# A change to a kernel

A Trainium2 kernel in raw Bass. Each change is traced through the code before it is run; then its result is given, and at the end why.

## The inputs

From the reference program:

~~~python
kernel_name = 'mk_xattn_seq_d4_seqx_r8_eb9bf3'
~~~

The reference program's inputs, by name, type and shape:

~~~text
x: float32 [8, 100, 256]
ctx_1024: float32 [8, 1444, 128]
pos_1xS: int32 [1, 100]
mask_BxS2_bk0: bool [8, 1444]
mask_BxS_ik0: int32 [8, 100]
L0_xattn_ln_q_g: float32 [256]
L0_xattn_ln_q_b: float32 [256]
L0_xattn_Wq: float32 [256, 1024]
L0_xattn_Wkv: float32 [128, 2048]
L0_xattn_Wo: float32 [1024, 256]
L0_xattn_attn_gate: float32 [1]
L0_xattn_ln_ff_g: float32 [256]
L0_xattn_ln_ff_b: float32 [256]
L0_xattn_W1: float32 [256, 1024]
L0_xattn_W2: float32 [1024, 256]
L0_xattn_ff_gate: float32 [1]
L1_xattn_ln_in_w: float32 [256]
L1_xattn_ln_post_attn_w: float32 [256]
L1_xattn_ln_post_cross_w: float32 [256]
L1_xattn_v_qkv: float32 [256, 768]
L1_xattn_l_qkv: float32 [256, 768]
L1_xattn_v_dense: float32 [256, 256]
L1_xattn_l_dense: float32 [256, 256]
L1_xattn_cq_w: float32 [256, 128]
L1_xattn_ckv_w: float32 [128, 256]
L1_xattn_cdense_w: float32 [128, 256]
L1_xattn_v_gate: float32 [256, 688]
L1_xattn_v_up: float32 [256, 688]
L1_xattn_v_down: float32 [688, 256]
L1_xattn_l_gate: float32 [256, 688]
L1_xattn_l_up: float32 [256, 688]
L1_xattn_l_down: float32 [688, 256]
L2_xattn_W_mem: float32 [256, 128]
L2_xattn_W_gate: float32 [256, 512]
L2_xattn_b_gate: float32 [256]
L2_xattn_norm_w: float32 [256]
L3_xattn_W_mem: float32 [256, 128]
L3_xattn_W_gate: float32 [256, 512]
L3_xattn_b_gate: float32 [256]
L3_xattn_norm_w: float32 [256]
~~~

## The kernel

This version passes the check below. Parts that the changes do not touch are left out, as marked.

~~~python
import numpy as np
import concourse.bass as bass
from concourse import mybir
from contextlib import ExitStack
FP32 = mybir.dt.float32
FP32R = mybir.dt.float32r
U8 = mybir.dt.uint8
I32 = mybir.dt.int32
ALU = mybir.AluOpType
ACT = mybir.ActivationFunctionType
AX = mybir.AxisListType
P = 128
B, S, D = 8, 100, 256
T = B * S
HALF = T // 2
C = D // P
SK, DM = 1444, 128
# ... lines 18 to 25 left out
CHUNKS = 12
# ... lines 27 to 34 left out
WIDE = dict(groups=[[128] * 4, [128] * 3, [128] * 3, [128, 128, 64]],
            q_pieces=[(0, 3), (3, 6), (6, 8), (8, 11), (11, 14), (14, 16)],
            tiles=[[c] for c in range(CHUNKS)], ring=3, item_slots=8, c_slot=3, rb_slot=8)
NARROW = dict(groups=[[S]], q_pieces=[(0, 1)],
              tiles=[[0, 1, 2, 3], [4, 5, 6, 7], [8, 9], [10, 11]], ring=2, item_slots=3, c_slot=1, rb_slot=3)
ATTS = [dict(WIDE, kind=0, c_pieces=2), dict(WIDE, kind=1, c_pieces=1),
# ... lines 41 to 44 left out
def batch_counts(a):
    nu = sum(len(g) for g in a["groups"])
    ng, nt, nq = len(a["groups"]), len(a["tiles"]), len(a["q_pieces"])
    return dict(raw_t=16, raw_n=32, raw_m=16 if a["kind"] == 0 else 0, q_in=16,
                t_hi=1, n_hi=1, t_lo=1, n_lo=1, bias=1 if a["kind"] == 0 else 0,
                qbd=1 if a["kind"] == 1 else 0, q_mm=nq, q_hi=nq, q_lo=nq,
# ... lines 51 to 53 left out
COUNTS = [batch_counts(a) for a in ATTS]
STARTED_BY = dict(sync=["raw_t", "raw_n", "raw_m", "q_in"],
                  vector=["t_hi", "n_hi", "bias", "q_lo", "s_neg", "nmax", "rden", "pt_lo", "o_ev"],
                  gpsimd=["t_lo", "n_lo", "qbd", "diag"],
                  scalar=["q_hi", "p_exp", "pt_hi", "rb_sb", "c_ev"],
                  tensor=["q_mm", "s_mm", "t_mm", "pv_mm", "rb_mm", "c_mm"])
def build_layers(nc, ins, out):
    ctx = ExitStack()
    with ctx:
# ... lines 63 to 68 left out
        wide = sb("wide", [P, 7, SK])
        work = sb("work", [P, 9160])
# ... lines 71 to 74 left out
        nhi = sb("nhi", [P, 2, CHUNKS, DM], FP32R)
        nlo = sb("nlo", [P, 2, CHUNKS, DM], FP32R)
# ... lines 77 to 87 left out
        vm = sb("vm", [P, T])
        cossin = sb("cossin", [P, 2, S])
        late = sb("late", [P, SK // 4])
        tgate = sb("tgate", [P, 2])
        negmin3 = sb("negmin3", [P, 7, 3])
        negmax = sb("negmax", [P, 7])
        den = sb("den", [P, 7])
        rdn = sb("rdn", [P, 7])
        ps = ctx.enter_context(nc.psum_tensor("ps", [P, 8, 512], FP32))
        mask_u8 = late[:, :].bitcast(U8)
        rot = late[:, 0:P]
        causal = late[0:S, P:P + S]
        raw = work[:, 0:1536]
        outT = work[:, 1536:3136]
        bias = work[:, 3136:6024].rearrange("p (j k) -> p j k", j=2)
# ... lines 103 to 108 stand in the diff
        rstd = work[:, 7936:8736]
        vtok = work[0:S, 6336:8384].rearrange("p (b d) -> p b d", b=B)
        wflat = wide[:, :, :].rearrange("p u k -> p (u k)")
        wq = wflat[:, 0:2048].rearrange("p (c n) -> p c n", c=C)
        wo = wflat[:, 0:2048].rearrange("p (c n) -> p c n", c=8)
        w1 = wflat[:, 2048:4096].rearrange("p (c n) -> p c n", c=C)
        w2 = wflat[:, 4096:6144].rearrange("p (c n) -> p c n", c=8)
        wqkv = wflat[:, 6144:9216].rearrange("p (e c n) -> p e c n", e=2, c=C)
        wcq = wflat[:, 9216:9472].rearrange("p (c n) -> p c n", c=C)
        wdn1 = wflat[:, 0:1024].rearrange("p (e c n) -> p e c n", e=2, c=C)
        kbd = wflat[:, 1024:4224].rearrange("p (j h q) -> p j h q", j=2, h=HEADS)
        sself = wflat[0:S, 4224:5824].rearrange("p (h q) -> p h q", h=HEADS)
        wgu = wflat[:, 0:5504].rearrange("p (g e c n) -> p g e c n", g=2, e=2, c=C)
        wdown = wflat[:, 5504:8576].rearrange("p (e c n) -> p e c n", e=2, c=FC1)
        gsilu = wflat[:, 8576:9376].rearrange("p (j t) -> p j t", j=2)
# ... lines 124 to 138 left out
        ctok = big[0:S, 7 * T + 512:7 * T + 768]
        cq = big[:, 0:T]
        cT = big[:, T:2 * T]
        qbd1 = big[:, 4 * T:6 * T]
        hexp = big[:, 0:12 * HALF].rearrange("p (e c t) -> p e c t", e=2, c=FC1)
        mc = big[:, 0:2 * T].rearrange("p (c t) -> p c t", c=C)
        gate = big[:, 2 * T:4 * T].rearrange("p (c t) -> p c t", c=C)
        ctxT = xn
        rotated = work[:, 4736:5536].rearrange("p (j t) -> p j t", j=2)
        postab = rbc[0:S, 0, 0:2 * P]
        pos_i = rbc[:, 0, 256:356].bitcast(I32)
        pos_f = rbc[:, 1, 100:200]
        pos_neg = rbc[:, 1, 200:300]
        onehot = rbc[0:S, 1, 0:S]
        tt_i = big[:, 0:T].bitcast(I32)
# ... lines 154 to 159 stand in the diff
        passed = {n: sem(f"passed_{n}") for n in ("loads", "scores")}
        load_consts = sem("load_consts")
        load_x = sem("load_x")
        load_w0 = sem("load_w0")
        load_wo = sem("load_wo")
        load_w12 = sem("load_w12")
        load_qkv = sem("load_qkv")
        load_w1att = sem("load_w1att")
        load_d1 = sem("load_d1")
        load_rot = sem("load_rot")
        load_cd = sem("load_cd")
        load_gu = sem("load_gu")
        load_down = sem("load_down")
        load_w23 = sem("load_w23")
        consts = sem("consts")
# ... lines 175 to 180 left out
        norm_ok = sem("norm_ok")
        gates_ok = sem("gates_ok")
        DENSE = ["q0", "o0", "f1", "f2", "qk", "rt", "vt", "d1", "cq", "cd", "gu", "dn", "g2", "g3"]
        mm = {n: sem(f"{n}_mm") for n in DENSE}
        ev = {n: sem(f"{n}_ev") for n in DENSE}
# ... lines 186 to 215 left out
        base = [{n: LEAD + B * sum(COUNTS[m][n] for m in range(l)) for n in A} for l in range(5)]
# ... lines 217 to 221 left out
        def wait(eng, l, name, i, j, k=0):
            eng.wait_ge(A[name], at(l, name, i, j, k))
        def carry_wait(eng, name):
            eng.sem_inc(passed[name], 1)
        def next_batch(i, j):
            return i, j + 1
        def plan(a, k, nxt):
            groups = a["groups"]
            last = k == len(groups) - 1
            ng = 0 if last else k + 1
            items = [("s", ng, u, j) for u in range(len(groups[ng])) for j in range(3)] if nxt or not last else []
            q_items = [("q", x) for x in range(len(a["q_pieces"]))] if nxt else []
            if last and len(groups) == 1:
                items = q_items + items
            elif k == len(groups) - 2:
# ... lines 237 to 239 left out
        def unit_index(a, g, u):
            return sum(len(x) for x in a["groups"][:g]) + u
        def unit_col(a, g, u):
            return sum(sum(x) for x in a["groups"][:g]) + sum(a["groups"][g][:u])
        def slot_of(a, g, u, j):
            odd = (g if len(a["groups"]) > 1 else j) % 2
# ... lines 246 to 250 left out
            return next(x + 1 for x in range(len(a["q_pieces"])) if q_cols(a, x)[1] >= min(col, q_cols(a, len(a["q_pieces"]) - 1)[1]))
        def s_cols(a):
            return P if a["kind"] < 2 else S
        block = ctx.enter_context(nc.Block())
        @block.sync
        def _(sp):
            for n in STARTED_BY["sync"]:
                sp.sem_inc(A[n], LEAD)
            sp.dma_start(x[:, :, :], ins["xT"]).then_inc(load_x, 16)
            for dst, src in [(vec[:, :], ins["vec"]), (ident[:, :], ins["ident"]),
                             (hmask8[:, :], ins["hmask8"]), (hmask16[:, :], ins["hmask16"]),
                             (tgate[:, :], ins["gates"].partition_broadcast(P)),
                             (postab, ins["postab"]), (pos_i, ins["pos"].partition_broadcast(P)),
                             (tt_i, ins["tt"].partition_broadcast(P))]:
                sp.dma_start(dst, src).then_inc(load_consts, 16)
# ... lines 266 to 280 stand in the diff
                            wait(sp, l, "q_mm", i, j - 1, 0)
                        carry_wait(sp, "loads")
                        if l == 0:
                            sp.dma_start(qb[:, j, :].rearrange("p (c t) -> p c t", c=8),
                                         big8[:, :, bass.ds(b * S, S)]).then_inc(A["q_in"], 16)
                        elif l == 1:
                            sp.dma_start(qb[:, j, 0:S], cq[:, bass.ds(b * S, S)]).then_inc(A["q_in"], 16)
                        else:
                            sp.dma_start(qb[:, j, 0:2 * S].rearrange("p (c t) -> p c t", c=C),
                                         x[:, :, bass.ds(b * S, S)]).then_inc(A["q_in"], 16)
                        if l == 0:
                            wait(sp, l, "bias", i, j - 1, 1)
# ... lines 293 to 308 stand in the diff
            sp.dma_start(w2, ins["w2"]).then_inc(load_w12, 16)
            for e in range(2):
                sp.dma_start(wqkv[:, e, :, :], ins["qkv"][e]).then_inc(load_qkv, 16)
            sp.dma_start(wcq, ins["wcq"]).then_inc(load_qkv, 16)
            sp.wait_ge(A["bias"], done(0, "bias"))
            sp.dma_start(rot, ins["rot"]).then_inc(load_rot, 16)
            sp.dma_start(causal, ins["causal"]).then_inc(load_rot, 16)
            sp.wait_ge(A["c_mm"], done(0, "c_mm"))
            sp.dma_start(wck, ins["wck"]).then_inc(load_w1att, 16)
            sp.dma_start(wcv, ins["wcv"]).then_inc(load_w1att, 16)
            sp.wait_ge(mm["o0"], 4)
            for e in range(2):
                sp.dma_start(wdn1[:, e, :, :], ins["dense1"][e]).then_inc(load_d1, 16)
            sp.wait_ge(rope, 16)
            sp.wait_ge(ev["vt"], 8)
            with sp.Fori(0, B // 2) as i:
                for j in range(2):
                    b = sp.snap(i * 2 + j)
                    sp.wait_ge(sa_ctt, i * 2 + (LEAD + j - 1))
                    carry_wait(sp, "loads")
# ... lines 329 to 336 stand in the diff
                for e in range(2):
                    sp.dma_start(wgu[:, g, e, :, :], ins["gu"][g, e]).then_inc(load_gu, 16)
            for e in range(2):
                sp.dma_start(wdown[:, e, 0:FC1 - 1, :], ins["down"][e, 0:(FC1 - 1) * P, :]
                             .rearrange("(c p) n -> p c n", p=P)).then_inc(load_down, 16)
                sp.dma_start(wdown[0:FF1 % P, e, FC1 - 1, :], ins["down"][e, (FC1 - 1) * P:FF1, :])\
                  .then_inc(load_down, 16)
            for l in (2, 3):
                if l == 2:
                    sp.wait_ge(mm["cd"], 4)
                else:
                    sp.wait_ge(mm["g2"], 4)
# ... lines 349 to 359 stand in the diff
        @block.tensor
        def _(pe):
            for n in STARTED_BY["tensor"]:
                pe.sem_inc(A[n], LEAD)
            pe.sem_inc(sa_ctt, LEAD)
            def bank(t, m):
                return ps[:, 4 * t + m % 4, 0:HALF]
            def half(ap, t):
                return ap[:, t * HALF:(t + 1) * HALF]
            def norm(n, centre):
                if centre:
                    for t in range(2):
                        if n == 0:
                            pe.wait_ge(load_x, 16)
                            pe.wait_ge(consts, 1)
                        else:
                            pe.wait_ge(ev["o0"], 2 * t + 2)
# ... lines 377 to 384 left out
            def dense(name, tiles, operands, ready):
                for t in range(2):
                    ready(t)
                    for m in range(tiles):
                        if m >= 4:
                            pe.wait_ge(ev[name], t * tiles + m - 3)
# ... lines 391 to 395 left out
            def attention(l):
                a = ATTS[l]
                groups, tiles, ring = a["groups"], a["tiles"], a["ring"]
                nu = sum(len(g) for g in groups)
                nq, nt, ngr = len(a["q_pieces"]), len(tiles), len(groups)
                def q_piece(i, j, xq):
# ... lines 402 to 409 left out
                    elif xq == 0:
# ... lines 411 to 419 left out
                    elif l == 1:
# ... lines 421 to 425 left out
                    last.then_inc(A["q_mm"], 1)
                def s_piece(i, j, g, u, jj):
# ... lines 428 to 433 left out
                    if n == 0:
                        wait(pe, l, "t_lo", i, j, 1)
# ... lines 436 to 447 left out
                def t_tile(i, j, k, c):
                    tt = k * nt + c
                    if c == 0:
                        wait(pe, l, "p_exp", i, j, unit_index(a, k, len(groups[k]) - 1) + 1)
# ... lines 452 to 454 left out
                    for ch in tiles[c]:
                        kr, ks = chunk_rows(ch), chunk_start(ch)
                        for u, rows in enumerate(groups[k]):
                            src = wide[0:rows, slot_of(a, k, u, j), ks:ks + kr]
# ... lines 459 to 461 left out
                def pv_tile(i, j, k, c):
                    p = j % 2
                    tt = k * nt + c
                    if c == 0:
                        wait(pe, l, "n_lo", i, j, 1)
                        wait(pe, l, "o_ev", i, j, k)
                    wait(pe, l, "pt_lo", i, j, tt + 1)
                    w = sum(groups[k])
                    for n, ch in enumerate(tiles[c]):
                        kr = chunk_rows(ch)
                        for r, (lh, rh) in enumerate([(nhi, pthi), (nhi, ptlo), (nlo, pthi)]):
                            last = pe.matmul(ps[:, 6, 0:w], lh[0:kr, p, ch, :],
                                             rh[0:kr, tt % ring, n * w:(n + 1) * w],
                                             start=ch == 0 and r == 0, stop=ch == CHUNKS - 1 and r == 2)
                    last.then_inc(A["pv_mm"], 1)
                def rb(i, j, k):
                    wait(pe, l, "diag", i, j, unit_index(a, k, len(groups[k]) - 1) + 1)
# ... lines 479 to 483 left out
                    for u, rows in enumerate(groups[k]):
# ... lines 485 to 488 left out
                def c_piece(i, j, xq):
                    if xq == 0:
                        wait(pe, l, "o_ev", i, j, ngr)
                        wait(pe, l, "rb_sb", i, j, ngr)
# ... lines 493 to 500 left out
                    elif l == 1:
# ... lines 502 to 514 left out
                def step(i, j, k, nxt, before=None):
                    last = k == ngr - 1
                    items = plan(a, k, nxt)
                    for s in range(nt + 2):
                        if s < nt:
                            t_tile(i, j, k, s)
                        for at_slot, it in items:
                            if at_slot == s:
                                item(*(next_batch(i, j) if last or it[0] == "q" else (i, j)), it)
                        if s >= 2:
                            pv_tile(i, j, k, s - 2)
                        if before is not None and s - a["c_slot"] in range(a["c_pieces"]):
                            c_piece(*before, s - a["c_slot"])
                        if s == a["rb_slot"]:
                            rb(i, j, k)
                for xq in range(nq):
                    q_piece(0, 0, xq)
                for u in range(len(groups[0])):
                    for jj in range(3):
                        s_piece(0, 0, 0, u, jj)
                step(0, 0, 0, True)
                with pe.Fori(0, B // 2 - 1) as i:
                    for j in range(2):
                        for k in range(1, ngr):
                            step(i, j, k, True)
                        step(i, j + 1, 0, True, before=(i, j))
                for j in range(2):
                    for k in range(1, ngr):
                        step(B // 2 - 1, j, k, j == 0)
                    if j == 0:
                        step(B // 2 - 1, 1, 0, False, before=(B // 2 - 1, 0))
                for xq in range(a["c_pieces"]):
                    c_piece(B // 2 - 1, 1, xq)
# ... lines 548 to 552 left out
            def ready(t):
                pe.wait_ge(norm_ok, 2 * t + 2)
                if t == 0:
                    pe.wait_ge(load_w0, 48)
                    pe.wait_ge(cossin_ok, 1)
            dense("q0", 8, lambda t, m: [(wq[:, c, m * P:(m + 1) * P], half(xn[:, c, :], t)) for c in range(C)], ready)
            pe.wait_ge(ev["q0"], 16)
            attention(0)
            def ready(t):
                pe.wait_ge(A["c_ev"], done(0, "c_ev"))
                pe.wait_ge(load_wo, 16)
            dense("o0", 2, lambda t, m: [(wo[:, c, m * P:(m + 1) * P], half(big8[:, c, :], t)) for c in range(8)], ready)
            norm(1, True)
            def ready(t):
                pe.wait_ge(norm_ok, 4 + 2 * t + 2)
                pe.wait_ge(load_w12, 32)
            dense("f1", 8, lambda t, m: [(w1[:, c, m * P:(m + 1) * P], half(xn[:, c, :], t)) for c in range(C)], ready)
            def ready(t):
                pe.wait_ge(ev["f1"], 8 * t + 8)
            dense("f2", 2, lambda t, m: [(w2[:, c, m * P:(m + 1) * P], half(big8[:, c, :], t)) for c in range(8)], ready)
# ... lines 573 to 575 left out
            def ready(t):
                pe.wait_ge(xe_l, t + 1)
                pe.wait_ge(load_qkv, 48)
            dense("qk", 4, lambda t, m: experts(wqkv, t, m), ready)
            for b in range(B):
                if b % 4 == 0:
                    pe.wait_ge(ev["qk"], 4 * (b // 4) + 4)
# ... lines 583 to 587 left out
            def ready(t):
                pe.wait_ge(ev["vt"], 4 * t + 4)
                pe.wait_ge(load_rot, 32)
            dense("rt", 4, lambda t, m: [(rot, half(qk[:, m, :], t))], ready)
# ... lines 592 to 620 left out
            with pe.Fori(0, B // 2 - 1) as i:
# ... lines 622 to 624 left out
            sa_scores(B // 2 - 1, 1)
            sa_rest(B // 2 - 1, 0)
            sa_rest(B // 2 - 1, 1)
            def ready(t):
                pe.wait_ge(xe_l, 2 + t + 1)
                pe.wait_ge(load_d1, 32)
            dense("d1", 2, lambda t, m: experts(wdn1, t, m), ready)
            norm(3, False)
            def ready(t):
                pe.wait_ge(norm_ok, 12 + 2 * t + 2)
            dense("cq", 1, lambda t, m: [(wcq[:, c, :], half(xn[:, c, :], t)) for c in range(C)], ready)
            pe.wait_ge(ev["cq"], 2)
# ... lines 637 to 639 left out
            def ready(t):
                pe.wait_ge(A["c_ev"], done(1, "c_ev"))
                pe.wait_ge(load_cd, 16)
            dense("cd", 2, lambda t, m: [(wcd[:, m * P:(m + 1) * P], half(cT, t))], ready)
            norm(4, False)
            for t in range(2):
# ... lines 646 to 661 left out
                pe.wait_ge(ev["gu"], t * FC1 + FC1)
                for m in range(C):
# ... lines 664 to 668 left out
                    last.then_inc(mm["dn"], 1)
            for l in (2, 3):
                name = f"g{l}"
                pe.wait_ge(load_w23, 48 * (l - 1))
                if l == 2:
                    pe.wait_ge(ev["dn"], 4)
                else:
                    pe.wait_ge(norm_ok, 24)
                attention(l)
                def ready(t):
                    pe.wait_ge(A["c_ev"], done(l, "c_ev"))
                dense(name, 2, lambda t, m: [(wgate[:, n, m * P:(m + 1) * P], half((x if n < 2 else mc)[:, n % 2, :], t))
                                             for n in range(4)], ready)
                norm(l + 3, False)
        @block.scalar
        def _(act):
# ... lines 685 to 707 left out
            def x_ready(n, t):
                if n == 2:
                    act.wait_ge(ev["f2"], 2 * t + 2)
                elif n == 3:
                    act.wait_ge(ev["d1"], 2 * t + 2)
                elif n == 4:
                    act.wait_ge(ev["cd"], 2 * t + 2)
                else:
                    act.wait_ge(fuse, 4 * (n - 5) + 2 * t + 2)
            def attention(l):
                a = ATTS[l]
                groups, tiles, ring = a["groups"], a["tiles"], a["ring"]
                nt, ngr = len(tiles), len(groups)
                scale = 1.0 if l < 2 else D ** -0.5
                def q_hi(i, j, xq):
                    wait(act, l, "q_mm", i, j, xq + 1)
# ... lines 724 to 726 left out
                def p_exp(i, j, g, u):
# ... lines 728 to 730 left out
                    act.activation(wide[0:m, s, :], wide[0:m, s, :], ACT.Exp, bias=negmax[0:m, s:s + 1], scale=-1.0,
                                   accum_out=den[0:m, s:s + 1]).then_inc(A["p_exp"], 1)
                def pt_hi(i, j, k, c):
                    tt = k * nt + c
                    kr = chunk_rows(tiles[c][0])
                    w = sum(groups[k]) * len(tiles[c])
# ... lines 737 to 740 left out
                def rb_out(i, j, k):
                    g_par = (k if ngr > 1 else j) % 2
                    w = sum(groups[k])
# ... lines 744 to 746 left out
                def c_out(i, j, xq):
# ... lines 748 to 751 left out
                    elif l == 1:
# ... lines 753 to 757 left out
                def step(i, j, k, nxt, before=None):
                    last = k == ngr - 1
                    items = plan(a, k, nxt)
                    bi = next_batch(i, j) if last else (i, j)
                    for s in range(nt + 2):
                        if s < nt:
                            pt_hi(i, j, k, s)
                        for at_slot, it in items:
                            if at_slot == s and it[0] == "q":
                                q_hi(*next_batch(i, j), it[1])
                        for at_slot, it in items:
                            if at_slot == s - 1 and it[0] == "s" and it[3] == 2:
                                p_exp(*bi, it[1], it[2])
                        if before is not None and s - a["c_slot"] in range(a["c_pieces"]):
                            c_out(*before, s - a["c_slot"])
                        if s == a["rb_slot"] + 1:
                            rb_out(i, j, k)
                for xq in range(len(a["q_pieces"])):
                    q_hi(0, 0, xq)
                for u in range(len(groups[0])):
                    p_exp(0, 0, 0, u)
                step(0, 0, 0, True)
                with act.Fori(0, B // 2 - 1) as i:
                    for j in range(2):
                        for k in range(1, ngr):
                            step(i, j, k, True)
                        step(i, j + 1, 0, True, before=(i, j))
                for j in range(2):
                    for k in range(1, ngr):
                        step(B // 2 - 1, j, k, j == 0)
                    if j == 0:
                        step(B // 2 - 1, 1, 0, False, before=(B // 2 - 1, 0))
                for xq in range(a["c_pieces"]):
                    c_out(B // 2 - 1, 1, xq)
            act.wait_ge(load_consts, 16 * 8)
            act.activation(tgate[:, :], tgate[:, :], ACT.Tanh).then_inc(gates_ok, 1)
            act.wait_ge(consts, 1)
            norm(0, True, eps5)
            act.wait_ge(consts, 2)
            for t in range(2):
                for m in range(8):
                    act.wait_ge(mm["q0"], 8 * t + m + 1)
                    act.activation(big8[:, m, t * HALF:(t + 1) * HALF], bank(t, m), ACT.Copy, scale=DH0 ** -0.5)\
                       .then_inc(ev["q0"], 1)
            attention(0)
            norm(1, True, eps5)
            for t in range(2):
                for m in range(8):
                    act.wait_ge(mm["f1"], 8 * t + m + 1)
                    act.activation(big8[:, m, t * HALF:(t + 1) * HALF], bank(t, m), ACT.Gelu).then_inc(ev["f1"], 1)
            norm(2, False, eps6)
            for t in range(2):
                for m in range(4):
                    act.wait_ge(mm["qk"], 4 * t + m + 1)
                    act.activation(qk[:, m, t * HALF:(t + 1) * HALF], bank(t, m), ACT.Copy).then_inc(ev["qk"], 1)
            for b in range(B):
                act.wait_ge(mm["vt"], b + 1)
                act.activation(vtok[:, b, :], ps[0:S, b, 0:D], ACT.Copy).then_inc(ev["vt"], 1)
# ... lines 816 to 826 left out
            with act.Fori(0, B // 2) as i:
# ... lines 828 to 831 left out
            for t in range(2):
                act.wait_ge(mm["cq"], t + 1)
                act.activation(cq[:, t * HALF:(t + 1) * HALF], bank(t, 0), ACT.Copy, scale=float(np.float32(CHD1 ** -0.5)))\
                   .then_inc(ev["cq"], 1)
# ... lines 836 to 845 left out
            for l in (2, 3):
                attention(l)
                name = f"g{l}"
                for t in range(2):
                    for m in range(C):
                        act.wait_ge(mm[name], 2 * t + m + 1)
                        act.activation(gate[:, m, t * HALF:(t + 1) * HALF], bank(t, m), ACT.Sigmoid,
                                       bias=vcol(f"b{l}", m)).then_inc(ev[name], 1)
                norm(l + 3, False, eps6)
        @block.vector
        def _(dve):
# ... lines 857 to 871 left out
            def norm(n, centre, g, bvec, dst=xn):
# ... lines 873 to 878 left out
                for t in range(2):
# ... lines 880 to 883 left out
                    for c in range(C):
                        d = dst[:, c, t * HALF:(t + 1) * HALF]
                        if bvec is None:
                            dve.tensor_scalar(d, d, vcol(g, c), None, ALU.mult).then_inc(norm_ok, 1)
                        else:
                            dve.tensor_scalar(d, d, vcol(g, c), vcol(bvec, c), ALU.mult, ALU.add).then_inc(norm_ok, 1)
            def residual(name, gcol=None):
                for t in range(2):
                    for m in range(C):
                        dve.wait_ge(mm[name], 2 * t + m + 1)
                        xs = x[:, m, t * HALF:(t + 1) * HALF]
                        if gcol is None:
                            dve.tensor_tensor(xs, bank(t, m), xs, ALU.add).then_inc(ev[name], 1)
                        else:
                            dve.scalar_tensor_tensor(xs, bank(t, m), tgate[:, gcol:gcol + 1], xs, ALU.mult, ALU.add)\
                               .then_inc(ev[name], 1)
            def expert_tokens(n, src, src_ready):
                for t in range(2):
                    src_ready(t)
                    dve.tensor_tensor(tok(xe[:, 0, :, :], t), tok(src, t), both(vm[:, t * HALF:(t + 1) * HALF]), ALU.mult)\
                       .then_inc(xe_v, 1)
            def attention(l):
                a = ATTS[l]
                groups, tiles, ring = a["groups"], a["tiles"], a["ring"]
                nu = sum(len(g) for g in groups)
                nt, ngr = len(tiles), len(groups)
                scale = 1.0 if l < 2 else D ** -0.5
                def t_hi(i, j):
                    wait(dve, l, "s_mm", i, j - 1, 0)
                    wait(dve, l, "raw_t", i, j, 16)
                    dve.tensor_copy(thi[:, j % 2, :], raw[:, 0:SK]).then_inc(A["t_hi"], 1)
# ... lines 915 to 921 stand in the diff
                        dve.tensor_scalar(bias[:, j % 2, :], mask_u8, BIG, -BIG, ALU.mult, ALU.add)\
                           .then_inc(A["bias"], 1)
                def q_lo(i, j, xq):
                    c0, c1 = q_cols(a, xq)
                    wait(dve, l, "q_hi", i, j, xq + 1)
                    dve.scalar_tensor_tensor(qlo[:, j % 2, c0:c1], ps[:, xq % 3, 0:c1 - c0], scale,
                                             qhi[:, j % 2, c0:c1].bitcast(FP32), ALU.mult, ALU.subtract)\
                       .then_inc(A["q_lo"], 1)
                def s_neg(i, j, g, u, jj):
                    n = 3 * unit_index(a, g, u) + jj
                    s = slot_of(a, g, u, j)
                    m = s_cols(a)
                    k0, k1 = PIECES[jj]
                    if n == 0 and l > 0 and isinstance(i, int) and i == 0:
# ... lines 936 to 942 left out
                    dve.tensor_tensor_reduce(out=wide[0:m, s, k0:k1], in0=ps[0:m, jj, 0:k1 - k0],
# ... lines 944 to 956 left out
                def pt_lo(i, j, k, c):
                    tt = k * nt + c
                    kr = chunk_rows(tiles[c][0])
                    w = sum(groups[k]) * len(tiles[c])
                    wait(dve, l, "pt_hi", i, j, tt + 1)
                    dve.tensor_tensor(ptlo[0:kr, tt % ring, 0:w], ps[0:kr, 3 + tt % ring, 0:w],
                                      pthi[0:kr, tt % ring, 0:w].bitcast(FP32), ALU.subtract).then_inc(A["pt_lo"], 1)
                def o_ev(i, j, k):
                    g_par = (k if ngr > 1 else j) % 2
                    w = sum(groups[k])
                    c0 = unit_col(a, k, 0)
                    if k == 0:
                        wait(dve, l, "c_mm", i, j, 0)
                    wait(dve, l, "rb_sb", i, j, k + 1)
# ... lines 971 to 977 stand in the diff
                    nb = next_batch(i, j)
                    for s in range(nt + 2):
                        for at_slot, it in items:
                            if at_slot == s:
                                if it[0] == "q":
                                    q_lo(*nb, it[1])
                                else:
                                    s_neg(*bi, *it[1:])
                                    if it[3] == 2:
                                        nmax(*bi, it[1], it[2])
                        if s < nt:
                            pt_lo(i, j, k, s)
                        for at_slot, it in items:
                            if at_slot == s - 2 and it[0] == "s" and it[3] == 2:
                                rden(*bi, it[1], it[2])
                        if nxt and ngr > 1:
                            if k == 0 and s == 3:
                                t_hi(*nb)
                            if k == 1 and s == 3:
# ... lines 997 to 1014 stand in the diff
                for u in range(len(groups[0])):
                    for jj in range(3):
                        s_neg(0, 0, 0, u, jj)
                    nmax(0, 0, 0, u)
                n_hi(0, 0)
                for u in range(len(groups[0])):
                    rden(0, 0, 0, u)
# ... lines 1022 to 1037 stand in the diff
            attention(0)
            dve.wait_ge(gates_ok, 1)
            residual("o0", 0)
            norm(1, True, "ln_ff_g", "ln_ff_b")
            residual("f2", 1)
            norm(2, False, "ln_in", None)
            expert_tokens(0, xn, lambda t: dve.wait_ge(norm_ok, 8 + 2 * t + 2))
            for t in range(2):
                for m in range(4):
                    n = 4 * t + m
                    q4 = qk[:, m, t * HALF:(t + 1) * HALF].rearrange("p (b s) -> p b s", s=S)
                    r4 = rotated[:, n % 2, :].rearrange("p (b s) -> p b s", s=S)
                    cos4 = cossin[:, 0, :].unsqueeze(1).to_broadcast([P, 4, S])
                    sin4 = cossin[:, 1, :].unsqueeze(1).to_broadcast([P, 4, S])
                    dve.wait_ge(mm["rt"], n + 1)
# ... lines 1053 to 1088 left out
            with dve.Fori(0, B // 2) as i:
# ... lines 1090 to 1098 left out
            expert_tokens(2, xn, lambda t: dve.wait_ge(norm_ok, 16 + 2 * t + 2))
            for t in range(2):
                for m in range(FC1):
# ... lines 1102 to 1105 left out
                    if n >= 1:
                        dve.wait_ge(ev["gu"], n)
                    dve.tensor_tensor(hgu[0:rows, :], ps[0:rows, 4 * t + (2 * m + 1) % 4, 0:HALF],
                                      gsilu[0:rows, m % 2, :], ALU.mult).then_inc(gu_h, 1)
                for m in range(C):
                    dve.wait_ge(mm["dn"], 2 * t + m + 1)
                    xs = x[:, m, t * HALF:(t + 1) * HALF]
                    dve.tensor_tensor(xs, bank(t, m), xs, ALU.add).then_inc(ev["dn"], 1)
            for l in (2, 3):
                attention(l)
                name = f"g{l}"
                for t in range(2):
                    for m in range(C):
                        dve.wait_ge(ev[name], 2 * t + m + 1)
# ... lines 1120 to 1127 left out
        def _(pool):
# ... lines 1129 to 1133 left out
            pool.memset(raw, 0.0)
# ... lines 1135 to 1137 left out
            pool.memset(ones[:, :], 1.0).then_inc(consts, 1)
# ... lines 1139 to 1150 left out
            pool.tensor_tensor(vm[:, :].rearrange("p (b s) -> p b s", b=B)[:, :, 0:S - 1],
                               tt_one[:, :, 0:S - 1], tt_one[:, :, 1:S], ALU.mult).then_inc(consts, 1)
            def tok(ap, t):
                return ap[:, :, t * HALF:(t + 1) * HALF]
            def expert_tokens(n, src):
                for t in range(2):
                    pool.wait_ge(xe_v, 2 * n + t + 1)
                    pool.tensor_tensor(tok(xe[:, 1, :, :], t), tok(src, t), tok(xe[:, 0, :, :], t), ALU.subtract)\
                        .then_inc(xe_l, 1)
            def attention(l):
                a = ATTS[l]
                groups = a["groups"]
                ngr = len(groups)
                def t_lo(i, j):
                    wait(pool, l, "t_hi", i, j, 1)
                    pool.tensor_tensor(tlo[:, j % 2, :], raw[:, 0:SK], thi[:, j % 2, :].bitcast(FP32), ALU.subtract)\
# ... lines 1167 to 1173 stand in the diff
                        wait(pool, l, "q_mm", i, j, 0)
                        wait(pool, l, "q_in", i, j, 16)
                        pool.tensor_tensor(qbd1.rearrange("p (h q) -> p h q", h=HEADS),
                                           qb[:, j % 2, 0:S].unsqueeze(1).to_broadcast([P, HEADS, S]),
                                           hmask16[:, :].unsqueeze(2).to_broadcast([P, HEADS, S]), ALU.mult)\
                            .then_inc(A["qbd"], 1)
                def make_diag(i, j, g, u):
                    s = slot_of(a, g, u, j)
                    m = s_cols(a)
                    if u == 0:
                        wait(pool, l, "rb_mm", i, j, g)
# ... lines 1185 to 1210 stand in the diff
            attention(0)
            expert_tokens(0, xn)
            def make_kbd(i, j):
                pool.wait_ge(sa_in[j], i * 32 + 32)
                for c in range(C):
                    ins_ = pool.tensor_tensor(kbd[:, j, 8 * c:8 * c + 8, :],
                                              qkb[:, j, 2 + c, :].unsqueeze(1).to_broadcast([P, 8, S]),
                                              hmask8[:, :].unsqueeze(2).to_broadcast([P, 8, S]), ALU.mult)
                ins_.then_inc(sa_kbd, 1)
            with pool.Fori(0, B // 2) as i:
                for j in range(2):
                    make_kbd(i, j)
            expert_tokens(1, ctxT)
            pool.wait_ge(load_w1att, 32)
            pool.memset(watt[:, 0:2048], 0.0).then_inc(wcv_step, 1)
# ... lines 1226 to 1228 left out
            pool.wait_ge(ev["cq"], 2)
# ... lines 1230 to 1232 left out
            for t in range(2):
                if t == 1:
                    pool.wait_ge(mm["dn"], 2)
                for m in range(FC1):
# ... lines 1237 to 1242 left out
                    pool.tensor_tensor(hexp[0:rows, 1, m, :], hgu[0:rows, :], hexp[0:rows, 0, m, :],
                                       ALU.subtract).then_inc(ev["gu"], 1)
            for l in (2, 3):
                if l == 2:
                    pool.wait_ge(mm["gu"], 4 * FC1)
                else:
                    pool.wait_ge(norm_ok, 24)
# ... lines 1250 to 1269 left out
def kernel(**inputs):
# ... lines 1271 to 1305 left out
    return y.transpose(2, 1, 0).reshape(B, S, D)
~~~

## The check

Each version is built for the chip and then run in the instruction-level simulator with its race detector on. The run must end, and the outputs must be finite and agree with the reference within bounds. A version can fail by a data race, a semaphore race, a deadlock, NaN or inf, wrong values, a read of memory that it has not written, or a refusal by the build. The simulator fills memory that was never written with NaN and refuses most reads of bytes that still belong to an earlier tile. The race detector takes semaphore waits and drains, with what follows from them, as order. Queue order serves between TensorE's matmuls and transposes, except in the row-tile case below; on another engine it does not order a compute instruction's write after an earlier compute instruction's read, whatever the distance. It also counts as data races, when nothing orders them, two engines on one PSUM bank and 32-partition quadrant, reads included; two matmuls from different row tiles of one tiling mode into one bank and quadrant; and two Pool instructions in which different Q7 cores both read or both write the same 16 partitions, the cores being counted from each operand's start partition. A wait on an engine's compute instruction covers its earlier compute instructions. Most reads of SBUF or PSUM bytes last written under another tensor's name are refused, padding included.

## Change 1, to the kernel above

~~~diff
--- before.py
+++ after.py
@@ -103,6 +103,7 @@
         rbc = work[:, 6024:7048].rearrange("p (j k) -> p j k", j=2)
         diag = work[:, 7048:7560].rearrange("p (j k) -> p j k", j=4)
         qb = work[:, 7560:9160].rearrange("p (j k) -> p j k", j=2)
+        raw_narrow = wide[:, 5:7, :].rearrange("p u k -> p (u k)")[:, 0:1536]
         xe = work[:, 1536:4736].rearrange("p (e c t) -> p e c t", e=2, c=C)
         xn = work[:, 4736:6336].rearrange("p (c t) -> p c t", c=C)
         xc = work[:, 6336:7936].rearrange("p (c t) -> p c t", c=C)
@@ -154,6 +155,8 @@
         tt_one = big[:, T:2 * T].rearrange("p (b s) -> p b s", b=B)
         VEC = {n: k for k, n in enumerate(
             ["ln_q_g", "ln_q_b", "ln_ff_g", "ln_ff_b", "ln_in", "ln_cross", "ln_post", "n2", "n3", "b2", "b3"])}
+        def raw_ctx(l):
+            return raw if len(ATTS[l]["groups"]) > 1 else raw_narrow
         def vcol(name, c):
             return vec[:, 2 * VEC[name] + c:2 * VEC[name] + c + 1]
         A = {n: sem(n) for names in STARTED_BY.values() for n in names}
@@ -266,15 +269,16 @@
             sp.dma_start(wq, ins["wq"]).then_inc(load_w0, 16)
             sp.dma_start(wk0, ins["wk0"]).then_inc(load_w0, 16)
             sp.dma_start(wv0, ins["wv0"]).then_inc(load_w0, 16)
-            def attention_loads(l):
-                a = ATTS[l]
+            def attention_loads(l, ready):
+                narrow = len(ATTS[l]["groups"]) == 1
                 with sp.Fori(0, B // 2) as i:
                     for j in range(2):
                         b = sp.snap(i * 2 + j)
-                        wait(sp, l, "n_lo", i, j - 1, 1)
+                        wait(sp, l, "t_lo" if narrow else "n_lo", i, j - 1, 1)
                         carry_wait(sp, "loads")
                         sp.dma_start(raw[:, 0:SK], ins["ctxT"][bass.ds(b, 1), :, :].rearrange("o p k -> p (o k)"))\
                           .then_inc(A["raw_t"], 16)
+                        ready()
                         if l == 1:
                             wait(sp, l, "qbd", i, j - 1, 0)
                         else:
@@ -293,16 +297,18 @@
                             carry_wait(sp, "loads")
                             sp.dma_start(mask_u8, ins["mask"][bass.ds(b, 1), :].rearrange("o k -> (o k)")
                                          .partition_broadcast(P)).then_inc(A["raw_m"], 16)
-                        wait(sp, l, "t_lo", i, j, 1)
+                        if narrow:
+                            wait(sp, l, "n_lo", i, j - 1, 1)
+                        else:
+                            wait(sp, l, "t_lo", i, j, 1)
                         carry_wait(sp, "loads")
                         ctx_b = ins["ctx"][bass.ds(b, 1), :, :]
-                        rawn = raw.rearrange("p (c d) -> p c d", c=CHUNKS)
+                        rawn = raw_ctx(l).rearrange("p (c d) -> p c d", c=CHUNKS)
                         sp.dma_start(rawn[:, 0:FULL, :], ctx_b[:, 0:FULL * P, :]
                                      .rearrange("o (c p) d -> p (o c) d", p=P)).then_inc(A["raw_n"], 16)
                         sp.dma_start(rawn[0:TAIL, FULL:CHUNKS, :], ctx_b[:, FULL * P:SK, :]
                                      .rearrange("o (c p) d -> p (o c) d", p=TAIL)).then_inc(A["raw_n"], 16)
-            sp.wait_ge(ev["q0"], 16)
-            attention_loads(0)
+            attention_loads(0, lambda: sp.wait_ge(ev["q0"], 16))
             sp.wait_ge(A["t_mm"], done(0, "t_mm"))
             sp.dma_start(wo, ins["wo"]).then_inc(load_wo, 16)
             sp.dma_start(w1, ins["w1"]).then_inc(load_w12, 16)
@@ -329,8 +335,7 @@
                     sp.dma_start(qkb[:, j, :, :], qk[:, :, bass.ds(b * S, S)]).then_inc(sa_in[j], 16)
                     sp.dma_start(vb[:, j, :], vtok[:, bass.ds(b, 1), :].rearrange("p o d -> p (o d)"))\
                       .then_inc(sa_in[j], 16)
-            sp.wait_ge(ev["cq"], 2)
-            attention_loads(1)
+            attention_loads(1, lambda: sp.wait_ge(ev["cq"], 2))
             sp.wait_ge(A["t_mm"], done(1, "t_mm"))
             sp.dma_start(wcd, ins["wcd"]).then_inc(load_cd, 16)
             for g in range(2):
@@ -349,11 +354,7 @@
                 sp.dma_start(wmem, ins["wmem"][l - 2]).then_inc(load_w23, 16)
                 sp.dma_start(wmemT, ins["wmemT"][l - 2]).then_inc(load_w23, 16)
                 sp.dma_start(wgate, ins["wgate"][l - 2]).then_inc(load_w23, 16)
-                if l == 2:
-                    sp.wait_ge(ev["dn"], 4)
-                else:
-                    sp.wait_ge(norm_ok, 24)
-                attention_loads(l)
+                attention_loads(l, (lambda: sp.wait_ge(ev["dn"], 4)) if l == 2 else (lambda: sp.wait_ge(norm_ok, 24)))
             sp.wait_ge(norm_ok, 28)
             sp.dma_start(out, x[:, :, :]).then_inc(stored, 16)
             sp.wait_ge(stored, 16)
@@ -915,7 +916,7 @@
                 def n_hi(i, j):
                     wait(dve, l, "pv_mm", i, j - 1, 0)
                     wait(dve, l, "raw_n", i, j, 32)
-                    dve.tensor_copy(nhi[:, j % 2, :, :], raw.rearrange("p (c d) -> p c d", c=CHUNKS)).then_inc(A["n_hi"], 1)
+                    dve.tensor_copy(nhi[:, j % 2, :, :], raw_ctx(l).rearrange("p (c d) -> p c d", c=CHUNKS)).then_inc(A["n_hi"], 1)
                 def make_bias(i, j):
                     if l == 0:
                         wait(dve, l, "raw_m", i, j, 16)
@@ -971,7 +972,7 @@
                     wait(dve, l, "pv_mm", i, j, (k + 1) * nt)
                     dve.tensor_tensor(outT[:, c0:c0 + w], ps[:, 6, 0:w], rbc[:, g_par, 0:w], ALU.mult)\
                        .then_inc(A["o_ev"], 1)
-                def step(i, j, k, nxt):
+                def step(i, j, k, nxt, after_next=False):
                     last = k == ngr - 1
                     items = plan(a, k, nxt)
                     bi = next_batch(i, j) if last else (i, j)
@@ -997,18 +998,18 @@
                                 n_hi(*nb)
                             if k == 1 and s == 6:
                                 make_bias(*nb)
+                        if ngr == 1:
+                            if s == 1 and nxt:
+                                n_hi(*nb)
+                            if s == 3 and after_next:
+                                t_hi(i, j + 2)
                     for at_slot, it in items:
                         if at_slot > nt - 1 and it[0] == "s" and it[3] == 2:
                             rden(*bi, it[1], it[2])
                     o_ev(i, j, k)
-                def step_narrow(i, j, nxt):
-                    nb = next_batch(i, j)
-                    if nxt:
-                        t_hi(*nb)
-                    step(i, j, 0, nxt)
-                    if nxt:
-                        n_hi(*nb)
                 t_hi(0, 0)
+                if ngr == 1:
+                    t_hi(0, 1)
                 make_bias(0, 0)
                 for xq in range(len(a["q_pieces"])):
                     q_lo(0, 0, xq)
@@ -1022,16 +1023,10 @@
                 with dve.Fori(0, B // 2 - 1) as i:
                     for j in range(2):
                         for k in range(ngr):
-                            if ngr > 1:
-                                step(i, j, k, True)
-                            else:
-                                step_narrow(i, j, True)
+                            step(i, j, k, True, True)
                 for j in range(2):
                     for k in range(ngr):
-                        if ngr > 1:
-                            step(B // 2 - 1, j, k, j == 0)
-                        else:
-                            step_narrow(B // 2 - 1, j, j == 0)
+                        step(B // 2 - 1, j, k, j == 0)
             dve.wait_ge(cossin_mm, 1)
             dve.tensor_copy(cossin[:, :, :], ps[:, 7, 0:2 * S].rearrange("p (n s) -> p n s", n=2)).then_inc(cossin_ok, 1)
             norm(0, True, "ln_q_g", "ln_q_b")
@@ -1167,7 +1162,7 @@
                         .then_inc(A["t_lo"], 1)
                 def n_lo(i, j):
                     wait(pool, l, "n_hi", i, j, 1)
-                    pool.tensor_tensor(nlo[:, j % 2, :, :], raw.rearrange("p (c d) -> p c d", c=CHUNKS),
+                    pool.tensor_tensor(nlo[:, j % 2, :, :], raw_ctx(l).rearrange("p (c d) -> p c d", c=CHUNKS),
                                        nhi[:, j % 2, :, :].bitcast(FP32), ALU.subtract).then_inc(A["n_lo"], 1)
                 def make_qbd(i, j):
                     if l == 1:
@@ -1185,26 +1180,32 @@
                     wait(pool, l, "rden", i, j, unit_index(a, g, u) + 1)
                     pool.tensor_tensor(diag[0:m, u, 0:m], ident[0:m, 0:m], rdn[0:m, s:s + 1].to_broadcast([m, m]),
                                        ALU.mult).then_inc(A["diag"], 1)
-                def step(i, j, k, nxt):
+                def step(i, j, k, nxt, after_next=False):
                     last = k == ngr - 1
-                    if nxt and k == 0:
+                    if nxt and k == 0 and ngr > 1:
                         t_lo(*next_batch(i, j))
+                    if nxt and ngr == 1:
+                        n_lo(*next_batch(i, j))
                     if nxt and k == 1:
                         make_qbd(*next_batch(i, j))
                     for _, it in plan(a, k, nxt):
                         if it[0] == "s" and it[3] == 2:
                             make_diag(*(next_batch(i, j) if last else (i, j)), it[1], it[2])
-                    if nxt and k == min(1, ngr - 1):
+                    if nxt and k == 1:
                         n_lo(*next_batch(i, j))
+                    if after_next and ngr == 1:
+                        t_lo(i, j + 2)
                 make_qbd(0, 0)
                 t_lo(0, 0)
+                if ngr == 1:
+                    t_lo(0, 1)
                 n_lo(0, 0)
                 for u in range(len(groups[0])):
                     make_diag(0, 0, 0, u)
                 with pool.Fori(0, B // 2 - 1) as i:
                     for j in range(2):
                         for k in range(ngr):
-                            step(i, j, k, True)
+                            step(i, j, k, True, True)
                 for j in range(2):
                     for k in range(ngr):
                         step(B // 2 - 1, j, k, j == 0)
~~~

### Trace

1. The hunks, in order.
- Alias `raw_narrow`: `wide` slots 5 and 6, flat columns 7220 to 8755.
- `raw_ctx(l)`: selects `raw` for wide layers, `raw_narrow` for narrow ones.
- `attention_loads(l, ready)`: the `raw_t` DMA now comes before `ready()`. The narrow gate on it becomes `t_lo`, and the narrow gate on `raw_n` becomes `n_lo` of the previous batch.
- Layer 0: the wait on `ev["q0"]` moves into the lambda. The waits on `ev["cq"]`, `ev["dn"]` and `norm_ok` move likewise for layers 1, 2 and 3.
- Vector: `n_hi` reads `raw_ctx`, the narrow `t_hi` runs two batches ahead inside `step`, and `step_narrow` goes.
- Pool: `n_lo` reads `raw_ctx`, narrow `n_lo` moves to the head of the step, and `t_lo(i, j + 2)` to its end.

2. Narrow T counts. The prologue does `t_hi(0, 0)` and `t_hi(0, 1)`. The Fori has 3 trips with j = 0, 1, so batches 2 to 7 follow from `t_hi(i, j + 2)`; the last is i=2, j=1, batch 7. The tail passes no `after_next`. That makes eight, and Pool's `t_lo` has the same eight. The parity `(j + 2) % 2` equals the batch parity. The counts agree with the eight SP loads.

3. Can the narrow order deadlock? SP order is raw_t(0), q_in(0), raw_n(0), raw_t(1), q_in(1), raw_n(1), raw_t(2). raw_t(1) needs t_lo(0), which Pool issues before n_lo(0). raw_n(1) needs n_lo(0). raw_t(2) needs t_lo(1), which is in Pool's prologue before n_lo(0). Vector's step 0 wants n_hi(1) at s=1: pv_mm of batches before 0 and raw_n(1), both reachable. At s=3 it wants t_hi(2): s_mm through batch 0, and raw_t(2). Pool's step 0 does n_lo(1) after n_hi(1), then diag(1) after rden(1), then t_lo(2). Vector's rden(1) does not need t_lo(2). In the middle, at batch 3, t_hi(5) needs raw_t(5), which needs t_lo(4), issued at the end of Pool's step 2. That follows diag(3), whose rden(3) is in Vector's step 2. No cycle appears in the printed lines.

4. Does t_hi(j+2) overwrite `thi` while it is used? It waits `s_mm` with (i, j+1, 0), meaning all scores through batch j. Pool's read of `thi[:, j % 2, :]` in t_lo(j) is older than raw_t(j+1)'s gate, hence also than raw_t(j+2). The wait on `raw_t` carries that order to Vector.

5. Does `raw_narrow` hold live bytes? At layer 2 its range overlaps `wdown` (5504 to 8575) and `gsilu` (from 8576). `ready()` waits `ev["dn"]` at 4 before the first `raw_n`, which covers the last matmuls with `wdown` and Vector's uses of `gsilu`. Score slots come from `slot_of`, whose body is left out, so the narrow slots cannot be confirmed. The tail chunk's rows beyond `TAIL` are not loaded, but `n_hi` copies them. They lie in `wide`, under the same name, where slots were written on 128 partitions by the wide layers. `pv_tile` reads only `0:kr`, so the stale values stay unused.

6. The early `raw_t` for narrow layers. At layer 2 the gate is t_lo of layer 1's last batch, while layer 1's n_hi and n_lo also read `raw`. SP has already waited `mm["cd"]` at 4. `cd` waits for all of layer 1's `c_ev`, which follow `pv_mm`, and `pv_tile` waits `n_lo`. That order holds. At layer 3, layer 2 used `raw` only for T, so `t_lo` suffices. Any other alias of `work[:, 0:1536]` stands in left-out lines.

7. The early `raw_t` at layer 0 is another moved write. SP's program before it is LEAD increments, the `x` load, eight constant loads, and `wq`, `wk0`, `wv0`. None of these is a wait. Then comes `wait(sp, l, "n_lo", i, j - 1, 1)`. At l=0, i=0, j=0 the target is LEAD + 0 - 1 + 1 = LEAD. `carry_wait` is only `eng.sem_inc(passed[name], 1)`; it orders nothing by itself.

8. Who else writes `raw` then? Pool does: `pool.memset(raw, 0.0)`, over work columns 0 to 1535 on all partitions. The DMA writes `raw[:, 0:SK]`, columns 0 to 1443. Is there an edge from the memset to the DMA? In the old code SP waited `ev["q0"]` at 16. ScalarE reached q0 only after `act.wait_ge(consts, 1)`, and `consts` is raised by Pool's later `memset(ones)`. A wait on that instruction covers Pool's earlier ones. That chain is what `ready()` held, and it now stands after the DMA.

9. Could the `n_lo` value LEAD supply the edge? `n_lo` is in `STARTED_BY["gpsimd"]`, and other engines raise their starting values by `sem_inc` first in the block. Pool's own such lines are left out. Before the memset, the increment orders nothing after it. If it came after, it would still be a sequencer instruction, and the Trainium skill's PSUM page says such an increment fires on dispatch of earlier work, not on completion, unless a drain carries it. No printed drain exists there. No real `n_lo` has happened, since that needs `raw_n`. The two writes to `raw` are therefore unordered. If the memset landed later it would also zero context data, but the detector sees the unordered pair first.

10. At layer 1 `raw_t` is likewise moved before `ev["cq"]` at 2. Layer 0's readers of `raw` are finished by then, through `done(0, "c_mm")`. The homes of `qkb` and `vb` are left out, so nothing is added there.

11. Weighing. The narrow schedule closes on counts, slots and gates as far as it is printed. The layer 0 context load against Pool's zeroing of `raw` has lost its only visible order, and it is met at the very start of the run on every schedule. A left-out drain or covering wait in Pool's first lines could still rescue it. The forecast is a data race on `raw`.

Verdict before the run: it fails with a data race (chance of passing: 10 in 100).

### Result

The version failed with a data race.

~~~text
RaceCondition: Single-core race (core 0)
WRITE(work) without proper synchronization with prior op WRITE(work) which is Pool instruction #7, but this WRITE is only synchronized with Pool instructions through #4. The current op is SDMA packets on HWDGE queue of SP (qSPDynamicHW) engines 0,1,2,3,4,5,6,7,8,9,10,11,12,13,14,15 (#12 on engine 0).
Prior Instruction I-15136 :  PL Memset out=[dt.float32@work_set:[[9160, 128], [1, 1536]]] mode=Const constant=0 
Current Instruction I-83 :  SP DMACopy out=[dt.float32@work_set:[[9160, 128], [1, 1444]], R64[SP_bcreg0_lo:SP_bcreg0_hi]] in=[dt.float32@in_ctxT_set:R[SP_tmp_81][[1444, 128], [1, 1444]], R64[SP_bcreg0_lo:SP_bcreg0_hi]] queue=qSPDynamicHW mode=Copy oob_is_err=True cce_op=AluOpType.bypass single_packet=False ant_dge_precooked=True  update:S[raw_t]+=16
~~~

## Trying a fix

Steps 7 to 9 found it: Pool instruction #7, the memset of 1536 columns of `work`, meets SP's layer 0 `raw_t` write of 1444 columns, ordered only through Pool #4. The repair must supply the memset's completion; `consts` at 1 does, leaving the load ahead of `ready()`.

~~~diff
--- before.py
+++ after.py
@@ -309,4 +309,5 @@
                         sp.dma_start(rawn[0:TAIL, FULL:CHUNKS, :], ctx_b[:, FULL * P:SK, :]
                                      .rearrange("o (c p) d -> p (o c) d", p=TAIL)).then_inc(A["raw_n"], 16)
+            sp.wait_ge(consts, 1)
             attention_loads(0, lambda: sp.wait_ge(ev["q0"], 16))
             sp.wait_ge(A["t_mm"], done(0, "t_mm"))
~~~

Pool raises `consts` on `memset(ones)`, after the memset of `raw`, so the wait orders the zeroing before the first context load. SP has already issued every constant load, so no cycle is likely, and the second `consts` increment follows the counted one. The remaining risk is a hidden fault: the early loads of layers 1 and 2 may meet left-out aliases in `work`, and `raw_narrow` may meet others in `wide`. Chance of passing: 70 in 100.

The patched version failed with a semaphore race.

~~~text
SemaphoreRace: SP (I-364) increments semaphore 103:q_in from 1296 to 1312 and is not ordered after PE (I-7201)'s wait for it >= 1296, which can be met by SP (I-333) (incremented it to 1296) and also by this update: on hardware the wait may pass after either.
~~~

### A second try, on top of the first

The race on `work` is gone; a second fault that it hid now shows. SP I-333 raises `q_in` to 1296 and SP I-364 to 1312, possibly before PE I-7201's wait for 1296 has passed. These are likely batches 0 and 1 of layer 2. The `q_in` load of batch j waits on `q_mm` only through batch j - 2. The missing order came from the old `raw_t` gate: `n_lo` of batch j - 1 follows `n_hi`, which followed `q_lo`, `q_hi` and `q_mm` there. Changing the narrow gate to `t_lo` cut that chain. A repair can order each narrow `q_in` increment after PE's wait for the previous batch. `q_mm` through batch j - 1 does so directly and leaves the early context loads alone; layer 3 shares the line.

~~~diff
--- before.py
+++ after.py
@@ -283,5 +283,5 @@
                             wait(sp, l, "qbd", i, j - 1, 0)
                         else:
-                            wait(sp, l, "q_mm", i, j - 1, 0)
+                            wait(sp, l, "q_mm", i, j if narrow else j - 1, 0)
                         carry_wait(sp, "loads")
                         if l == 0:
~~~

PE raises `q_mm` for batch j - 1 after its `q_in` wait, in its step j - 2 or its prologue, so each later increment follows. That step needs no `q_in` or `raw_n` of batch j, and `raw_t` of batch j precedes the new wait on SP, so no cycle appears. `raw_t` and `raw_n` keep their own chains through `t_lo` and `n_lo`. What remains is a left-out alias, or a left-out narrow slot that meets `raw_narrow`. Chance of passing: 77 in 100.

The patched version passed the check.

The last run confirms the two patches together. The first was also run alone and removed the race on `work`; the second was not run alone, and no version was run on a chip. Both add order that was missing and cure their faults: the memset before the first context load, and one narrow `q_in` load at a time against PE's wait. A narrow `q_in` load can no longer overlap the previous batch's query matmuls. Naming layer 2 rested on the left-out LEAD. No other printed place needs mending.

## Why change 1 failed

The check takes semaphore waits as order, and a wait on an engine's compute instruction covers its earlier compute instructions. Before the change, `sp.wait_ge(ev["q0"], 16)` stood ahead of the layer 0 loads and brought that order.

The second fault has its own rule: an increment that a `>=` wait does not count is safe when it is ordered after the wait, or after the increments that the wait counted. Two `q_in` loads that could both be in flight met neither condition.

The chip is exposed too. The Trainium skill's overview page calls unsynchronised access to the same memory a real hazard, and a late memset would zero context. Its DMA page warns that, when two DMAs in flight share one semaphore, early completions of the later one can satisfy a wait for the first.

The trace in hindsight. The forecast was right. Step 8 decided it, and step 7 had correctly reduced the `n_lo` target to LEAD.

Step 11 is false in "The narrow schedule closes on counts, slots and gates", as the second run shows. Step 3 lists both `q_in` loads but tests only deadlock, and no step asks whether they can be in flight together.

The first result settles step 9's doubt about a hidden drain in Pool's left-out lines. Step 5's slots and step 10's homes of `qkb` and `vb` rested on left-out lines; the passing run reported no fault there.

To carry over. When a DMA is hoisted above a wait, list every earlier writer and reader of its destination, start-up memsets included, and check that the remaining waits still order each of them; a wait already met by starting increments that come before those writers and readers orders none. Where its gate is loosened, also check each later DMA increment, on this semaphore or on another that the gate protected: it must be ordered after the wait that does not count it, or after the increments which that wait counted.
